# A change to a kernel

A Trainium2 kernel in Tile. Each change is traced through the code before it is run; then its result is given, and at the end why.

## The inputs

The reference program's inputs, by name, type and shape:

~~~text
x: float32 [8, 56, 56, 192]
L0_conv_p_w: float32 [576, 192]
L0_conv_p_b: float32 [576]
L0_conv_q_w: float32 [576, 192]
L0_conv_q_b: float32 [576]
L0_conv_v_w: float32 [576, 192]
L0_conv_v_b: float32 [576]
L0_conv_o_w: float32 [192, 576]
L0_conv_o_b: float32 [192]
L0_conv_slope: float32 [1, 576]
L0_conv_t1_w0: float32 [32, 1]
L0_conv_t1_b0: float32 [32]
L0_conv_t1_ws: float32 [3, 32, 32]
L0_conv_t1_bs: float32 [3, 32]
L0_conv_t1_wo: float32 [576, 32]
L0_conv_t1_bo: float32 [576]
L0_conv_t2_w0: float32 [32, 1]
L0_conv_t2_b0: float32 [32]
L0_conv_t2_ws: float32 [3, 32, 32]
L0_conv_t2_bs: float32 [3, 32]
L0_conv_t2_wo: float32 [576, 32]
L0_conv_t2_bo: float32 [576]
L1_conv_p_w: float32 [576, 192]
L1_conv_p_b: float32 [576]
L1_conv_q_w: float32 [576, 192]
L1_conv_q_b: float32 [576]
L1_conv_v_w: float32 [576, 192]
L1_conv_v_b: float32 [576]
L1_conv_o_w: float32 [192, 576]
L1_conv_o_b: float32 [192]
L1_conv_slope: float32 [1, 576]
L1_conv_t1_w0: float32 [32, 1]
L1_conv_t1_b0: float32 [32]
L1_conv_t1_ws: float32 [3, 32, 32]
L1_conv_t1_bs: float32 [3, 32]
L1_conv_t1_wo: float32 [576, 32]
L1_conv_t1_bo: float32 [576]
L1_conv_t2_w0: float32 [32, 1]
L1_conv_t2_b0: float32 [32]
L1_conv_t2_ws: float32 [3, 32, 32]
L1_conv_t2_bs: float32 [3, 32]
L1_conv_t2_wo: float32 [576, 32]
L1_conv_t2_bo: float32 [576]
L2_conv_dw_kernel: float32 [7, 7, 1, 192]
L2_conv_dw_bias: float32 [192]
L2_conv_ln_gamma: float32 [192]
L2_conv_ln_beta: float32 [192]
L2_conv_w0: float32 [192, 768]
L2_conv_b0: float32 [768]
L2_conv_w1: float32 [768, 192]
L2_conv_b1: float32 [192]
L2_conv_gamma: float32 [192]
L3_conv_Wq: float32 [192, 192]
L3_conv_Wk: float32 [192, 192]
L3_conv_Wv: float32 [192, 192]
L3_conv_Wfc: float32 [192, 192]
L3_conv_bfc: float32 [192]
L3_conv_pos_embedding: float32 [13, 13]
~~~

## The kernel

This version passes the check below. Parts that the changes do not touch are left out, as marked.

~~~python
import math
from contextlib import ExitStack
import numpy as np
import concourse.bacc as bacc
import concourse.bass as bass
import concourse.tile as tile
from concourse import mybir
from concourse.bass_utils import run_bass_kernel_spmd
from concourse.masks import make_identity
F32 = mybir.dt.float32
AF = mybir.ActivationFunctionType
ALU = mybir.AluOpType
AX = mybir.AxisListType
PSUM = bass.MemoryType.PSUM
DRAM = bass.MemoryType.DRAM
B, H, W, C = 8, 56, 56, 192
T = H * W
HALF = [slice(0, 64), slice(64, 128)]
CH = 96
TT = 448
NT = T // TT
D1 = 576
DC = 64
GN_EPS = 1e-5
def view(ap, offset, dims):
    return bass.AP(ap.tensor, ap.offset + offset, [ap.ap[0], *dims])
def chunked(ap):
    return ap.rearrange("(k p) t -> p k t", p=CH)
class Net:
    def __init__(self, ctx, tc, dram, inputs):
        self.tc, self.nc, self.dram, self.inp = tc, tc.nc, dram, inputs
        nc = self.nc
        self.const = ctx.enter_context(tc.tile_pool(name="const", bufs=1))
        self.ident = self.const.tile([128, 128], F32, name="ident")
        make_identity(nc, self.ident)
        self.pmat = self.const.tile([128, 6, 128], F32, name="pmat")
        nc.sync.dma_start(self.pmat, inputs["pmat"])
        self.gneps = self.const.tile([128, 1], F32, name="gneps")
        nc.gpsimd.memset(self.gneps, GN_EPS)
    def gn_apply(self, out, x, gn, b, k):
        self.nc.vector.tensor_scalar(
            out, x, gn[:, k, b, 0:1], gn[:, k, b, 1:2], ALU.mult, ALU.add
        )
    def pair_gn_tile(self, name):
        return self.const.tile([128, B // 2, 3, 2], F32, name=name)
    def pair_gn_finish(self, pool, st, gn, j):
        nc = self.nc
        mv = pool.tile([128, 3, 2], F32, name="gn_mv", bufs=2)
        for k in range(3):
            nc.vector.bn_aggr(mv[:, k, :], st[:, k].rearrange("p t s -> p (t s)"))
        def grouped(v):
            ps = self.bank2()[:, 0]
            for m, o, i, n in (
                (0, 0, 0, 2), (1, 0, 2, 1), (2, 1, 2, 1), (3, 2, 2, 1), (4, 2, 0, 1), (5, 2, 1, 1)
            ):
                nc.tensor.matmul(
                    ps[:, o : o + n],
                    self.pmat[:, m, :],
                    v[:, i : i + n],
                    start=m == 0,
                    stop=m == 5,
                )
            return ps[:, :3]
        mean = pool.tile([128, 3], F32, name="gn_mean", bufs=2)
        nc.vector.tensor_copy(mean, grouped(mv[:, :, 0]))
        dev = pool.tile([128, 3], F32, name="gn_dev", bufs=2)
        nc.vector.tensor_sub(dev, mv[:, :, 0], mean)
        nc.vector.tensor_mul(dev, dev, dev)
        nc.vector.tensor_add(dev, dev, mv[:, :, 1])
        std = pool.tile([128, 3], F32, name="gn_std", bufs=2)
        nc.scalar.activation(std, grouped(dev), AF.Sqrt, bias=self.gneps)
        nc.vector.reciprocal(gn[:, j, :, 0], std)
        nc.vector.scalar_tensor_tensor(
            gn[:, j, :, 1], mean, -1.0, gn[:, j, :, 0], ALU.mult, ALU.mult
        )
    def load_pair(self, to, xs, j, tok):
        self.nc.sync.dma_start(to, xs[j, :, :, tok].rearrange("k p t -> p k t"))
    def store_pair(self, xs, j, tok, of):
        self.nc.gpsimd.dma_start(xs[j, :, :, tok].rearrange("k p t -> p k t"), of)
    def store_samples(self, xs, j, tok, of):
        for s in range(2):
            self.nc.gpsimd.dma_start(xs[j + 4 * s, 0:128, tok], of[:, s, :])
            self.nc.gpsimd.dma_start(xs[j + 4 * s, 128:C, tok], of[HALF[s], 2, :])
    def decay_tables(self, L, p, tables):
        nc, inp = self.nc, self.inp
        tv = p.tile([32, 111], F32, name="tv", bufs=1)
        nc.sync.dma_start(tv, inp["tvec"])
        pows = []
        for c in range(5):
            m = min(128, D1 - 128 * c)
            sl = p.tile([128, 1], F32, name="sl")
            nc.sync.dma_start(sl[:m], inp[f"{L}_slope"][128 * c : 128 * c + m, :])
            nc.vector.tensor_scalar(sl[:m], sl[:m], 0.0, 1.0, ALU.max, ALU.min)
            nc.vector.tensor_scalar(sl[:m], sl[:m], 1.0 - 0.95, 0.95, ALU.mult, ALU.add)
            pw = p.tile([128, 64], F32, name="pw", bufs=5)
            nc.gpsimd.memset(pw[:m, 0:1], 1.0)
            n = 1
            while n < 64:
                nc.vector.tensor_scalar(
                    pw[:m, n : 2 * n], pw[:m, 0:n], sl[:m], None, ALU.mult
                )
                n *= 2
                if n < 64:
                    sq = p.tile([128, 1], F32, name="sl")
                    nc.vector.tensor_mul(sq[:m], sl[:m], sl[:m])
                    sl = sq
            pows.append(pw)
        for d in range(2):
            t = f"{L}_t{d + 1}"
            w0 = p.tile([32, 2], F32, name="w0")
            nc.sync.dma_start(w0[:, 0:1], inp[f"{t}_w0"])
            nc.sync.dma_start(w0[:, 1:2], inp[f"{t}_b0"])
            ws = p.tile([32, 3, 32], F32, name="ws")
            nc.sync.dma_start(ws, inp[f"{t}_ws"])
            bs = p.tile([32, 3], F32, name="bs")
            nc.sync.dma_start(bs, inp[f"{t}_bs"])
            wo = p.tile([32, D1], F32, name="wo")
            nc.sync.dma_start(wo, inp[f"{t}_wo"])
            bo = p.tile([128, 5], F32, name="bo")
            nc.sync.dma_start(bo, inp[f"{t}_bo"])
            h = p.tile([32, 111], F32, name="h")
            nc.vector.tensor_scalar(h, tv, w0[:, 0:1], w0[:, 1:2], ALU.mult, ALU.add)
            nc.vector.tensor_scalar(h, h, 0.0, None, ALU.max)
            for i in range(3):
                hp = self.bank2()[:32, 0, :111]
                nc.tensor.matmul(hp, ws[:, i, :], h, start=True, stop=True)
                h = p.tile([32, 111], F32, name="h")
                nc.vector.tensor_scalar(h, hp, bs[:, i : i + 1], 0.0, ALU.add, ALU.max)
            for c in range(5):
                m = min(128, D1 - 128 * c)
# ... lines 131 to 134 left out
                a = p.tile([128, 112], F32, name="a")
                nc.gpsimd.memset(a[:m, 111:112], 0.0)
                back = view(pows[c][:m], 55, [[-1, 55]])
                for lo, hi, dec in ((0, 55, back), (55, 111, pows[c][:m, 0:56])):
                    nc.vector.scalar_tensor_tensor(
                        view(a[:m], 110 - lo, [[-1, hi - lo]]),
                        ap[:m, lo:hi],
                        bo[:m, c : c + 1],
                        dec,
                        ALU.add,
                        ALU.mult,
                    )
                nc.sync.dma_start(tables[d][128 * c : 128 * c + m, :], a[:m])
    def input_stats(self, xs, gn, j0, p):
        nc = self.nc
        for j in (j0, j0 + 1):
            st = self.tp.tile([128, 3, 14, 6], F32, name="st", bufs=2)
            for t in range(NT):
                x = p.tile([128, 3, TT], F32, name="x", bufs=7)
                self.load_pair(x, xs, j, slice(t * TT, (t + 1) * TT))
                for k in range(3):
                    nc.vector.bn_stats(st[:, k, t, :], x[:, k, :])
            self.pair_gn_finish(self.tp, st[:, :, :NT], gn, j)
    def tno_qv(self, L, j0, xs, gn, qv):
        nc, p, inp = self.nc, self.tp, self.inp
        GT = 256
        wb = p.tile([128, 3, 2 * D1], F32, name="wq", bufs=1)
# ... lines 162 to 164 left out
        def load(g):
            t0, n = g * GT, min(GT, T - g * GT)
            x = p.tile([128, 2, 3, GT], F32, name="t6")
            of = xs[j0 : j0 + 2, :, :, t0 : t0 + n].rearrange("j k p t -> p (j k) t")
            nc.sync.dma_start(x[:, :, :, :n].rearrange("p j k t -> p (j k) t"), of)
            return x, t0, n
        def normalize(x, t0, n):
            for j in range(2):
                for k in range(3):
                    nc.scalar.activation(
                        x[:, j, k, :n],
                        x[:, j, k, :n],
                        AF.Identity,
                        bias=gn[:, j0 + j, k, 1:2],
                        scale=gn[:, j0 + j, k, 0:1],
                    )
        def unit(x, s, m, c0, n, z):
            pps = [(c, min(256, n - c), self.bank2()) for c in range(0, n, 256)]
            for part in range(2):
                for c, k, pp in pps:
                    for j in range(2):
                        for b in range(2):
                            rows = HALF[b] if part else slice(0, 128)
                            nc.tensor.matmul(
                                pp[:m, b, 256 * j : 256 * j + k],
                                x[rows, j, 2 if part else b, s : s + m],
                                w[rows, part, c0 + c : c0 + c + k],
                                start=part == 0 and j == 0,
                                stop=part == 1 and j == 1,
                            )
            for c, k, pp in pps:
                nc.vector.tensor_add(
                    z[:m, c : c + k, :],
                    view(pp[:m], 0, [[1, k], [256, 4]]),
                    view(bias[:m], c0 + c, [[1, k], [0, 4]]),
                )
        def multiply(m, n, z, at, c0):
            k = n // 128
            for f in stores:
                f()
            prod = p.tile([128, 4, DC * 4], F32, name="t4")
            half = z[:m, :n, :].rearrange("p (n h c) b -> p n h (c b)", h=2, c=DC)
            nc.vector.tensor_mul(prod[:m, :k], half[:, :, 0], half[:, :, 1])
            n0 = c0 // 128
            stores[:] = [
                lambda: nc.sync.dma_start(
                    qv[2 * n0 : 2 * n0 + 2 * k, at : at + m, :].rearrange("n t e -> t n e"),
                    prod[:m, :k].rearrange("p n (h e) -> p (n h) e", h=2),
                )
            ]
        stores = []
        groups = -(-T // GT)
        loaded = [load(0), load(1)]
        normalize(*loaded[0])
        late = None
        for g in range(groups):
            x, t0, n = loaded.pop(0)
            for s in range(0, n, 128):
                m = min(128, n - s)
                for c0 in range(0, 2 * D1, 512):
                    k = min(512, 2 * D1 - c0)
                    z = p.tile([128, 512, 4], F32, name="t8")
                    unit(x, s, m, c0, k, z)
                    nc.scalar.activation(z[:m, :k, :], z[:m, :k, :], AF.Silu)
                    if late is not None:
                        multiply(*late)
                    late = (m, k, z, t0 + s, c0)
                    if c0 == 0 and s == 0 and g + 2 < groups:
                        loaded.append(load(g + 2))
                    if c0 == 512 and s + 128 >= n and g + 1 < groups:
                        normalize(*loaded[0])
                    yield 5.3 * k / 512
        multiply(*late)
        stores[0]()
    def tno_toeplitz(self, j0, tables, qv, o):
        nc, p = self.nc, self.tz
        PR = H // 2
        def load(n):
            blk, d = divmod(n, 2)
            q = p.tile([128, H, 128], F32, name="q", bufs=2)
            if d == 0:
                for half, eng in ((0, nc.sync), (1, nc.scalar)):
                    of = qv[2 * blk + half, :T].rearrange("(h w) e -> w h e", w=W)
                    eng.dma_start(q[64 * half : 64 * half + W], of)
            else:
                of = qv[2 * blk : 2 * blk + 2].rearrange("n (h w) e -> (n h) (w e)", w=W)
                nc.scalar.dma_start(q.rearrange("p i e -> p (i e)"), of)
            return q
        def matrices(n):
            blk, d = divmod(n, 2)
            tab = tables[d]
            for half in range(2):
                at = tab.offset + (blk * DC + 32 * half) * 112
                src = bass.AP(tab.tensor, at, [[1, H], [112, 32], [1, H]])
                to = self.tms[n % 2][64 * half : 64 * half + H, : 32 * H]
                nc.scalar.dma_start(to.rearrange("p (c w) -> p c w", w=H), src)
        def along(n, q, ot, g):
            tm = self.tms[n % 2]
            pt = self.bank2()
            for j in range(4):
                c = 4 * g + j
                for s in range(2):
                    for r in range(2):
                        rows = slice(64 * r, 64 * r + 56)
                        nc.tensor.matmul(
                            pt[64 * s : 64 * s + 64, r, j * 112 : (j + 1) * 112],
# ... lines 271 to 279 left out
        def turned(d, ot, s, r, i0, n):
            pz = self.bank2().rearrange("p k (i q) -> p (k i) q", q=128)
            for i in range(n):
                at = (r * PR + i0 + i) * 128
                nc.tensor.transpose(pz[:, i, :120], ot[:120, at : at + 128], self.ident[:120, :120])
            if d == 0:
                to = view(s, r * T + i0 * W + 55, [[W, n], [PR * W, 2], [-1, W]])
                nc.vector.tensor_copy(to, view(pz, 0, [[128, n], [64, 2], [1, 56]]))
            else:
                to = view(s, r * T + 55 * W + i0, [[-W, H], [PR, 2], [1, n]])
                nc.vector.tensor_add(to, to, view(pz, 0, [[1, 56], [64, 2], [128, n]]))
        def store(blk, s, half):
            for b in range(4):
                part, row = divmod(blk * DC + 32 * half, 128)
                if part < 4:
                    part += b // 2 * 4
                else:
                    part, row = 8, row + b // 2 * 64
                to = o[j0 + b % 2, part, row : row + 32, :]
                nc.gpsimd.dma_start(to, s[32 * b : 32 * b + 32, half, :])
        NS = 2 * (D1 // DC)
        loaded = []
        for n in range(2):
            loaded.append(load(n))
            matrices(n)
        late = []
        for n in range(NS):
            blk, d = divmod(n, 2)
            q = loaded.pop(0)
            ot = p.tile([128, 2 * PR * 128], F32, name="ot", bufs=1)
            if d == 0:
                s = p.tile([128, 2, T], F32, name="s", bufs=1)
            for g in range(8):
                along(n, q, ot, g)
                if g % 4 == 3:
                    if g == 7 and n + 2 < NS:
                        loaded.append(load(n + 2))
                        matrices(n + 2)
                    yield 3.2
                    for f in late:
                        store(*f)
                    late = []
            for u in range(8):
                turned(d, ot, s, u // 4, u % 4 * 7, 7)
                if u % 4 == 3:
                    yield 3.2
                    for f in late:
                        store(*f)
                    late = [(blk, s, u // 4)] if d == 1 else []
        for f in late:
            store(*f)
    def tno_out(self, L, j0, xs, gn, o, ys, gn_next):
        nc, p, inp = self.nc, self.tp, self.inp
        N = 224
        wo = p.tile([128, 2 * D1 + 5 * C + 7], F32, name="wo", bufs=1)
        pw = wo[:, : 2 * D1].rearrange("p (k c) -> p k c", k=2)
        ow = wo[:, 2 * D1 : 2 * D1 + 5 * C].rearrange("p (k c) -> p k c", k=5)
        pb, ob = wo[:, 2 * D1 + 5 * C : -2], wo[:, -2:]
        for to, name in ((pw, "pw"), (ow, "ow"), (pb, "pb"), (ob, "ob")):
            nc.sync.dma_start(to, inp[f"{L}_{name}"])
        def load(j, t):
            tok = slice(t * N, (t + 1) * N)
            x6 = p.tile([128, 2, 3, N], F32, name="t6")
            self.load_pair(x6[:, 0], xs, j, tok)
            s = p.tile([128, 9, N], F32, name="t8")
            nc.sync.dma_start(s, o[j, :, :, tok].rearrange("k p t -> p k t"))
            return x6, s
        def normalize(j, x6):
            for k in range(3):
                nc.vector.tensor_scalar(
                    x6[:, 1, k, :],
                    x6[:, 0, k, :],
                    gn[:, j, k, 0:1],
                    gn[:, j, k, 1:2],
                    ALU.mult,
                    ALU.add,
                )
        def step(now, before, after):
            if now:
                xn, s = now[2][:, 1], now[3]
                gs = [self.bank2() for i in range(2)]
            if before:
                g = before[3]
            P = self.bank2()
            po2, rem = P[:, 0, 256 : 256 + N], P[:, 1, 256 : 256 + N]
            mm = nc.tensor.matmul
            if now:
                for c in range(4):
                    for b in range(2):
                        mm(
                            gs[c // 2][:, b, c % 2 * 256 : c % 2 * 256 + N],
                            pw[:, 0, 128 * c : 128 * c + 128],
                            xn[:, b],
                            start=c % 2 == 0,
                            stop=False,
                        )
            if before:
                for b in range(2):
                    for c in range(4):
                        mm(P[:, b, :N], ow[:, c, 0:128], g[:, 4 * b + c], start=c == 0, stop=False)
            if now:
                for c in range(4):
                    for b in range(2):
                        mm(
                            gs[c // 2][:, b, c % 2 * 256 : c % 2 * 256 + N],
                            pw[HALF[b], 1, 128 * c : 128 * c + 128],
                            xn[HALF[b], 2],
                            start=False,
                            stop=c % 2 == 1,
                        )
            if before:
                for b in range(2):
                    mm(P[:, b, :N], ow[HALF[b], 4, 0:128], g[HALF[b], 8], start=False, stop=b == 1 and not now)
            if now:
                for b in range(2):
                    mm(rem[HALF[b]], pw[:, 0, 512:D1], xn[:, b], start=not before, stop=False)
            if before:
                for c in range(4):
                    for b in range(2):
                        mm(po2[HALF[b]], ow[:, c, 128:C], g[:, 4 * b + c], start=False, stop=False)
            for b in range(2):
                if now:
                    mm(rem[HALF[b]], pw[HALF[b], 1, 512:D1], xn[HALF[b], 2], start=False, stop=True)
                if before:
                    e = 1 - b
                    mm(po2[HALF[e]], ow[HALF[e], 4, 128:C], g[HALF[e], 8], start=False, stop=True)
            if now:
                for i in range(2):
                    pg = p.tile([128, 2, 2, N], F32, name="t4")
                    for c in range(2):
                        nc.scalar.activation(
                            pg[:, c],
                            view(gs[i], c * 256, [[512, 2], [1, N]]),
                            AF.Silu,
                            bias=pb[:, 2 * i + c : 2 * i + c + 1],
                        )
                    to = view(s, 2 * i * N, [[N, 2], [4 * N, 2], [1, N]])
                    nc.vector.tensor_mul(to, to, pg)
            if after:
                normalize(*after)
            if before:
                j, t, x6, g, st = before
                x, y = x6[:, 0], g[:, 0:3]
                nc.vector.scalar_tensor_tensor(
                    y[:, 0:2], P[:, :, :N], ob[:, 0:1], x[:, 0:2], ALU.add, ALU.add
                )
                nc.vector.scalar_tensor_tensor(y[:, 2], po2, ob[:, 1:2], x[:, 2], ALU.add, ALU.add)
            if now:
                pg = p.tile([128, N], F32, name="t4")
                nc.scalar.activation(pg, rem, AF.Silu, bias=pb[:, 4:5])
                nc.vector.tensor_mul(s[:, 8], s[:, 8], pg)
            if before:
                for k in range(3):
                    nc.vector.bn_stats(st[:, k, t, :], y[:, k, :])
                self.store_pair(ys, j, slice(t * N, (t + 1) * N), y)
                if t == T // N - 1:
                    self.pair_gn_finish(p, st, gn_next, j)
        tiles = [(j, t) for j in (j0, j0 + 1) for t in range(T // N)]
        before = None
        ahead = load(*tiles[0])
        normalize(j0, ahead[0])
        for n, (j, t) in enumerate(tiles):
            if t == 0:
                st = p.tile([128, 3, T // N, 6], F32, name="st", bufs=2)
            now = (j, t, *ahead, st)
            after = None
            if n + 1 < len(tiles):
                ahead = load(*tiles[n + 1])
                after = tiles[n + 1][0], ahead[0]
            step(now, before, after)
            before = now
            yield 10.7
        step(None, before, None)
    def tno_layers(self, x0, x1, x2, gn):
        tc, nc = self.tc, self.nc
        LS = ("L0", "L1")
        tables = [
            [self.dram.tile([D1, 112], F32, name=f"{L}_tab{d}") for d in range(2)] for L in LS
        ]
        qvs = {
            j0: self.dram.tile([D1 // 32, 64 * W, 128], F32, name=f"qv{j0}") for j0 in (0, 2)
        }
        o = [self.dram.tile([B // 2, 9, 128, T], F32, name=f"{L}_sum") for L in LS]
        x = (x0, x1, x2)
        with ExitStack() as ctx:
            self.tp = ctx.enter_context(tc.tile_pool(name="tp", bufs=3))
            ps = ctx.enter_context(tc.tile_pool(name="tn_ps", bufs=4, space=PSUM))
            self.bank2 = lambda: ps.tile([128, 2, 512], F32, name="bank2")
            Q = lambda i, j0: self.tno_qv(LS[i], j0, x[i], gn[i], qvs[j0])
            O = lambda i, j0: self.tno_out(LS[i], j0, x[i], gn[i], o[i], x[i + 1], gn[i + 1])
            TZ = lambda i, j0: self.tno_toeplitz(j0, tables[i], qvs[j0], o[i])
            QT, OT, TT_ = 25 * 2.25 * 5.3, 28 * 10.7, 72 * 3.2
            def weave(lane, steps=None, lo=0.04, hi=0.92):
                total, done, given = sum(t for _, t in lane), 0.0, 0.0
                for gen, _ in lane:
                    for dt in gen:
                        done += dt
                        want = (done / total - lo) / (hi - lo) * TT_
                        while steps is not None and given < want:
                            more = next(steps, None)
                            if more is None:
                                break
                            given += more
                for more in steps or ():
                    pass
            with tc.tile_pool(name="tab", bufs=2) as tab:
                self.input_stats(x0, gn[0], 0, tab)
                self.decay_tables("L0", tab, tables[0])
                first = Q(0, 0)
                for n in range(20):
                    next(first)
                self.input_stats(x0, gn[0], 2, tab)
                none = tab.tile([112, 512], F32, name="none", bufs=1)
                nc.gpsimd.memset(none, 0.0)
                for qv in qvs.values():
                    to = qv[:, T:].rearrange("n (p k) e -> p n (k e)", p=112)
                    nc.gpsimd.dma_start(to, view(none, 0, [[0, D1 // 32], [1, 512]]))
                self.decay_tables("L1", tab, tables[1])
                weave([(first, QT)])
            self.tz = ctx.enter_context(tc.tile_pool(name="tz", bufs=1))
            self.tms = []
            for i in range(2):
                tm = self.tz.tile([120, 32 * H + 8], F32, name=f"tm{i}")
                nc.gpsimd.memset(tm, 0.0)
                self.tms.append(tm)
            weave([(Q(0, 2), QT)], TZ(0, 0))
            weave([(O(0, 0), OT), (Q(1, 0), QT)], TZ(0, 2))
            weave([(O(0, 2), OT), (Q(1, 2), QT)], TZ(1, 0))
            weave([(O(1, 0), OT)], TZ(1, 2))
            weave([(O(1, 2), OT)])
    def convnext(self, L, xs, gn, ys, gn_next, gnd):
        nc, tc, inp = self.nc, self.tc, self.inp
        PR = H // 2
        PO = PR + 1
        with ExitStack() as outer:
            p0 = outer.enter_context(tc.tile_pool(name="cn", bufs=1))
            one = lambda name, shape: p0.tile(shape, F32, name=name)
            w0 = one("w0", [128, 2, 768])
            nc.sync.dma_start(w0, inp[f"{L}_w0"])
            b0 = one("b0", [128, 6])
            nc.sync.dma_start(b0, inp[f"{L}_b0"])
            w1 = one("w1", [128, 6, C])
            nc.sync.dma_start(w1, inp[f"{L}_w1"].rearrange("(c p) e -> p c e", p=128))
            vec = one("vec", [128, 2, 4])
            nc.sync.dma_start(vec, inp[f"{L}_vec"])
            nc.vector.tensor_mul(vec[:, :, 3:4], vec[:, :, 3:4], vec[:, :, 2:3])
            dwb = one("dwb", [112, C])
            nc.sync.dma_start(dwb, inp[f"{L}_dwb"])
            eps = one("eps", [128, 1])
            nc.gpsimd.memset(eps, 1e-6)
            y = one("y", [112, PO, 2, 2 * C])
            def conv(j0):
                with tc.tile_pool(name="cv", bufs=2) as p, tc.tile_pool(
                    name="cv_ps", bufs=2, space=PSUM
                ) as ps:
                    def tokens(part):
                        n = 1 if part else 2
                        xts = [p.tile([112, PO, DC, 4], F32, name="xt") for i in range(n)]
                        for xt in xts:
                            nc.gpsimd.memset(xt[:, 0], 0.0)
                        for t in range(NT):
                            tok = slice(t * TT, (t + 1) * TT)
                            x = p.tile([128, 4, TT], F32, name="x")
                            for j in range(2):
                                for s in range(2):
                                    if part and s == 0:
                                        nc.sync.dma_start(x[:, j, :], xs[j0 + j, 2, :, tok])
                                    elif not part:
                                        nc.sync.dma_start(x[:, 2 * j + s, :], xs[j0 + j, s, :, tok])
                            for i in range(2 * n):
                                j, k = (i, 2) if part else (i // 2, i % 2)
                                nc.scalar.activation(
                                    x[:, i, :],
                                    x[:, i, :],
                                    AF.Identity,
                                    bias=gn[:, j0 + j, k, 1:2],
                                    scale=gn[:, j0 + j, k, 0:1],
                                )
                            for i in range(0, 4, 2):
                                pt = ps.tile([112, 2, 512], F32, name="pt")
                                for r in range(2):
                                    for k in range(2 * n):
# ... lines 562 to 565 left out
                                        )
                                for k, xt in enumerate(xts):
                                    to = xt[:, 4 * t + i + 1 : 4 * t + i + 3]
                                    of = view(pt, 64 * k, [[512, 2], [1, DC], [64 * n, 4]])
                                    if k:
                                        nc.scalar.copy(to, of)
                                    else:
                                        nc.vector.tensor_copy(to, of)
                        return xts
                    def block(c0, xt):
                        for g in range(0, DC, 8):
                            pc = ps.tile([112, 8, 128], F32, name="pc")
                            for i in range(8):
                                c = c0 + g + i
                                if i % 4 == 0:
                                    cm = p.tile([128, 4, 4, 112], F32, name="cm", bufs=4)
                                    nc.sync.dma_start(
                                        cm.rearrange("p c k w -> p (c k w)"), inp[f"{L}_cm"][c // 4]
                                    )
                                for n, k in enumerate((1, 2, 0, 3)):
                                    m0, m1 = 2 if k == 0 else 0, min(PO, PR + 2 - k)
                                    nc.tensor.matmul(
                                        pc[:, i, 4 * m0 : 4 * m1],
                                        cm[:112, i % 4, k, :],
                                        xt[:, m0 - 1 + k : m1 - 1 + k, g + i, :],
                                        start=n == 0 and i % 4 == 0,
                                        stop=n == 3 and i % 4 == 3,
                                    )
                            c = c0 + g
                            gap, at = (64, c) if c >= 128 else (256, c)
                            nc.vector.tensor_add(
                                view(y, at, [[2 * C, 2 * PO], [gap, 2], [1, 8]]),
# ... lines 598 to 605 left out
            def mlp(j0):
                with tc.tile_pool(name="ml", bufs=2) as p, tc.tile_pool(
                    name="ml_ps", bufs=1, space=PSUM
                ) as ps:
                    self.bank2 = lambda: ps.tile([128, TT], F32, name="pp", bufs=4)[:, None, :]
                    mv = p.tile([112, PO, 4, 2], F32, name="mv", bufs=1)
                    rstd = p.tile([112, PO, 4], F32, name="rstd", bufs=1)
                    ych = y.rearrange("p m j c -> p m (j c)")
                    def stats(m0, m1):
                        for m in range(m0, m1):
                            for b in range(4):
                                st = p.tile([112, 6], F32, name="ln_st", bufs=4)
                                nc.vector.bn_stats(st, ych[:, m, b * C : (b + 1) * C])
                                nc.vector.bn_aggr(mv[:, m, b, :], st)
                        nc.scalar.activation(
                            rstd[:, m0:m1, :], mv[:, m0:m1, :, 1], AF.Sqrt, bias=eps[:112]
                        )
                        nc.vector.reciprocal(rstd[:, m0:m1, :], rstd[:, m0:m1, :])
                    def normalize(m):
                        for b in range(4):
                            v = ych[:, m, b * C : (b + 1) * C]
                            nc.vector.tensor_scalar(
                                v, v, mv[:, m, b, 0:1], rstd[:, m, b : b + 1], ALU.subtract, ALU.mult
                            )
                    def channels(t, j):
                        z = p.tile([128, 3, TT], F32, name="z")
                        for k in range(3):
                            pz = ps.tile([128, 512], F32, name="pz")
                            at = slice(128 * k, 128 * k + 128)
                            for i in range(4):
                                nc.tensor.transpose(
                                    pz[:, i * 112 : (i + 1) * 112], y[:, 4 * t + i, j, at], self.ident[:112, :112]
                                )
                            lo = 0 if t else W
                            bs = dict(bias=vec[:, k % 2 if k < 2 else 0, 1:2], scale=vec[:, k % 2 if k < 2 else 0, 0:1])
                            nc.scalar.activation(z[:, k, lo:], pz[:, lo:TT], AF.Identity, **bs)
                            if t == 0:
                                pz = ps.tile([128, 512], F32, name="pz")
                                nc.tensor.transpose(pz[:, :112], y[:, PR, j, at], self.ident[:112, :112])
                                nc.scalar.activation(z[:, k, :W], pz[:, :W], AF.Identity, **bs)
                        return z
                    Z = (0, 2, 1)
                    def expand(t, j, z):
                        h = p.tile([128, 2, 6, TT], F32, name="h")
                        for n in range(3):
                            flip = n % 2
                            cs = (2 * n, 2 * n + 1)
                            phs = {(c, s): ps.tile([128, TT], F32, name="pp", bufs=4) for c in cs for s in range(2)}
                            for part in (1, 0) if flip else (0, 1):
                                for c in cs:
                                    for s in range(2):
                                        rows = HALF[s] if part else slice(0, 128)
                                        nc.tensor.matmul(
                                            phs[c, s],
                                            w0[rows, part, 128 * c : 128 * c + 128],
                                            z[rows, Z[2 if part else s], :],
                                            start=part == flip,
                                            stop=part != flip,
                                        )
                            for c in cs:
                                for s in range(2):
                                    nc.scalar.activation(h[:, s, c, :], phs[c, s], AF.Gelu, bias=b0[:, c : c + 1])
                        return h
                    def pieces(t):
                        return [(0, (8 * t - 1) * W, TT)] if t else [(0, 55 * W, W), (W, 0, TT - W)]
                    def contract(t, j, h, st):
                        x = p.tile([128, 3, TT], F32, name="x")
                        for to, at, n in pieces(t):
                            self.load_pair(x[:, :, to : to + n], xs, j, slice(at, at + n))
                        po = [ps.tile([128, TT], F32, name=f"po{k}") for k in range(3)]
                        for s in range(2):
# ... lines 677 to 685 left out
                        o = p.tile([128, 3, TT], F32, name="o")
# ... lines 687 to 692 left out
                        for k in range(3):
                            nc.vector.bn_stats(st[:, k, t, :], o[:, k, :])
                        for of, at, n in pieces(t):
                            self.store_samples(ys, j, slice(at, at + n), o[:, :, of : of + n])
                        if t == NT - 1:
                            self.pair_gn_finish(p, st, gn_next, j)
                            for s in range(2):
                                at = (j + 4 * s) * C
# ... lines 701 to 704 left out
                    sts = [p.tile([128, 3, NT, 6], F32, name=f"st{j}", bufs=1) for j in range(2)]
                    pending = None
                    for t in range(NT):
                        for m in ([PR] if t == 0 else []) + list(range(4 * t, 4 * t + 4)):
                            normalize(m)
                        for j in range(2):
                            z = channels(t, j)
                            now = (t, j0 + j, expand(t, j, z), sts[j])
                            if t == 0 and j == 0:
                                stats(8, PR)
                            if pending is not None:
                                contract(*pending)
                            pending = now
                    contract(*pending)
            for j0 in range(0, B // 2, 2):
                conv(j0)
                mlp(j0)
    def attention(self, L, xs, gnd, ys, vd):
        nc, tc, inp = self.nc, self.tc, self.inp
        HT = T // 8
        ST = HT // 4
        HR = HT * 6
        WR = 49
        NG = 3
        with tc.tile_pool(name="at", bufs=2) as p, tc.tile_pool(
            name="at_ps", bufs=4, space=PSUM
        ) as ps:
            one = lambda name, shape: p.tile(shape, F32, name=name, bufs=1)
            bank2 = lambda: ps.tile([128, 2, 512], F32, name="bank2")
            gn = one("gn", [CH, 2, B, 2])
            for b in range(B):
                nc.sync.dma_start(gn[:, :, b, :], chunked(gnd[b * C : (b + 1) * C, :]))
            ws = []
            for n in ("Wq", "Wk", "Wv"):
                w = one(n, [CH, 2, C])
                nc.sync.dma_start(w, chunked(inp[f"{L}_{n}"]))
                ws.append(w)
            wfc = one("wfc", [128, 6, C])
            for i in range(4):
# ... lines 744 to 754 left out
            NE = 5
            ering = []
            for i in range(NE):
                e = one(f"e{i}", [128, 2, 8, 64])
                nc.gpsimd.memset(e, 0.0)
                ering.append(e)
            count = [0]
            def project(b, hh):
                raw = p.tile([CH, 2, 4, 7, W], F32, name="raw", bufs=3)
                for i in range(4):
                    r = 14 * i + 7 * hh + 3
                    for a, n in ((0, 7),) if r + 7 <= H else ((0, H - r), (H - r, 7 - H + r)):
                        at = (r + a) % H * W
                        nc.sync.dma_start(
                            raw[:, :, i, a : a + n, :].rearrange("p k h w -> p k (h w)"),
                            chunked(xs[b])[:, :, at : at + n * W],
                        )
                xr = p.tile([CH, 2, 4 * 7, W], F32, name="xr", bufs=1)
                rw = raw.rearrange("p k i h w -> p k (i h) w")
                for k in range(2):
                    for c, n, c2 in ((3, 53, 0), (0, 3, 53)):
                        to, of = xr[:, k, :, c2 : c2 + n], rw[:, k, :, c : c + n]
                        if k == 0:
                            self.gn_apply(to, of, gn, b, k)
                        else:
                            nc.scalar.activation(
# ... lines 781 to 784 left out
                v = p.tile([128, 4, 24, 32], F32, name="v", bufs=2)
                for i in range(4):
# ... lines 787 to 796 left out
                    vs = p.tile([ST, 2, 2 * C], F32, name="vs", bufs=3)
# ... lines 798 to 812 left out
                for m in range(2):
                    yield
                    f = p.tile([128, HR + 16], F32, name=f"f{m}", bufs=2)
# ... lines 816 to 839 left out
            def scores(hh, g, i, qf, kf):
# ... lines 841 to 866 left out
                mx = p.tile([128, 16], F32, name="mx", bufs=6)
# ... lines 868 to 870 left out
                sm = p.tile([128, 16], F32, name="sm", bufs=6)
# ... lines 872 to 875 left out
            def weighted(g, es, v, ot):
                po = bank2()
                for i in range(2):
# ... lines 879 to 886 left out
                    et = p.tile([113, 8, 113], F32, name="et", bufs=3)
# ... lines 888 to 910 left out
            def out(b, hh, raw, ot):
# ... lines 912 to 931 left out
                for i in range(4):
                    r = 14 * i + 7 * hh + 3
                    for a, n in ((0, 7),) if r + 7 <= H else ((0, H - r), (H - r, 7 - H + r)):
# ... lines 935 to 938 left out
                        )
            def step(gen):
                try:
                    next(gen)
                except StopIteration as end:
                    return end.value
                return None
# ... lines 946 to 951 left out
            for n, (b, hh) in enumerate(units):
# ... lines 953 to 955 left out
                ot = p.tile([128, HR], F32, name="ot")
# ... lines 957 to 972 left out
def acts(dram, name, shape=(C, T)):
    return [dram.tile(list(shape), F32, name=f"{name}_{b}") for b in range(B)]
def _col5(v):
    return np.concatenate([v, np.zeros(64, v.dtype)]).reshape(5, 128).T
def pairs(x):
    a, b = x[: B // 2], x[B // 2 :]
    return np.stack([a[:, :128], b[:, :128], np.concatenate([a[:, 128:], b[:, 128:]], 1)], 1)
# ... lines 980 to 1005 left out
    at = np.arange(W)
# ... lines 1007 to 1023 left out
def attention_arrays(L, g):
    a = {f"{L}_{n}": g(n) for n in ("Wq", "Wk", "Wv", "Wfc")}
    a[f"{L}_bfc"] = g("bfc").reshape(2, CH).T
    at = np.arange(49)
    by = at[None] // 7 - at[:, None] // 7 + 6, at[None] % 7 - at[:, None] % 7 + 6
    pos = np.zeros((128, 49), np.float32)
    pos[0:49] = pos[64:113] = g("pos_embedding")[by]
    a[f"{L}_pos"] = pos
    return a
def masks():
    off = np.float32(-1e30)
    at = np.arange(49)
    parted = lambda late: np.where(late[:, None] == late[None], np.float32(0.0), off)
    lower, right = parted(at // 7 >= 4), parted(at % 7 >= 4)
    m = np.zeros((128, 3, 8, 49), np.float32)
    m[0:49, 1, 7] = right
    m[64:113, 2] = lower[:, None]
    return m
# ... lines 1042 to 1044 left out
    at = np.arange(128)
# ... lines 1046 to 1056 left out
def kernel(**inputs):
# ... lines 1058 to 1069 left out
    inp = {
        n[3:]: nc.dram_tensor(n, a.shape, F32, kind="ExternalInput").ap() for n, a in arrays.items()
    }
    out = nc.dram_tensor("out", (B, C, T), F32, kind="ExternalOutput").ap()
    with tile.TileContext(nc) as tc, ExitStack() as ctx:
        dram = ctx.enter_context(tc.tile_pool(name="dram", bufs=1, space=DRAM))
        net = Net(ctx, tc, dram, inp)
        gn = [net.pair_gn_tile(f"gn{i}") for i in range(4)]
        gnd = dram.tile([B * C, 2], F32, name="gnd")
        x0 = inp["x"]
        x1, x2 = (dram.tile([B // 2, 3, 128, T], F32, name=f"x{i}") for i in (1, 2))
        x3 = dram.tile([B, C, T], F32, name="x3")
# ... lines 1082 to 1089 left out
~~~

## The check

Each version is built for the chip and then run in the instruction-level simulator with its race detector on. The run must end, and the outputs must be finite and agree with the reference within bounds. A version can fail by a data race, a semaphore race, a deadlock, NaN or inf, wrong values, a read of memory that it has not written, or a refusal by the build. The simulator fills memory that was never written with NaN and refuses most reads of bytes that still belong to an earlier tile. Tile gives a tile its slot at its first write; tiles of one tag take their slots in the order in which the code first writes them, while other ready work may be reordered; a deadlock over slots is found when the kernel is built. The race detector takes semaphore waits and drains, with what follows from them, as order. Queue order serves between TensorE's matmuls and transposes, except in the row-tile case below; on another engine it does not order a compute instruction's write after an earlier compute instruction's read, whatever the distance. It also counts as data races, when nothing orders them, two engines on one PSUM bank and 32-partition quadrant, reads included; two matmuls from different row tiles of one tiling mode into one bank and quadrant; and two Pool instructions in which different Q7 cores both read or both write the same 16 partitions, the cores being counted from each operand's start partition. A wait on an engine's compute instruction covers its earlier compute instructions. Most reads of SBUF or PSUM bytes last written under another tensor's name are refused, padding included.

## Change 1, to the kernel above

~~~diff
--- before.py
+++ after.py
@@ -214,7 +214,9 @@
             ]
         stores = []
         groups = -(-T // GT)
-        loaded = [load(0), load(1)]
+        loaded = [load(0)]
+        yield 0.0
+        loaded.append(load(1))
         normalize(*loaded[0])
         late = None
         for g in range(groups):
@@ -337,26 +339,24 @@
         pb, ob = wo[:, 2 * D1 + 5 * C : -2], wo[:, -2:]
         for to, name in ((pw, "pw"), (ow, "ow"), (pb, "pb"), (ob, "ob")):
             nc.sync.dma_start(to, inp[f"{L}_{name}"])
-        def load(j, t):
-            tok = slice(t * N, (t + 1) * N)
-            x6 = p.tile([128, 2, 3, N], F32, name="t6")
-            self.load_pair(x6[:, 0], xs, j, tok)
+        def load_x(j, t):
+            x = p.tile([128, 3, 2 * N], F32, name="t6")
+            self.load_pair(x, xs, j, slice(t * N, (t + 2) * N))
+            return x
+        def load_s(j, t):
             s = p.tile([128, 9, N], F32, name="t8")
-            nc.sync.dma_start(s, o[j, :, :, tok].rearrange("k p t -> p k t"))
-            return x6, s
-        def normalize(j, x6):
+            nc.sync.dma_start(s, o[j, :, :, t * N : (t + 1) * N].rearrange("k p t -> p k t"))
+            return s
+        def normalize(j, x):
+            xn = p.tile([128, 3, N], F32, name="t4")
             for k in range(3):
                 nc.vector.tensor_scalar(
-                    x6[:, 1, k, :],
-                    x6[:, 0, k, :],
-                    gn[:, j, k, 0:1],
-                    gn[:, j, k, 1:2],
-                    ALU.mult,
-                    ALU.add,
+                    xn[:, k, :], x[:, k, :], gn[:, j, k, 0:1], gn[:, j, k, 1:2], ALU.mult, ALU.add
                 )
+            return xn
         def step(now, before, after):
             if now:
-                xn, s = now[2][:, 1], now[3]
+                xn, s = now[5], now[3]
                 gs = [self.bank2() for i in range(2)]
             if before:
                 g = before[3]
@@ -415,11 +415,10 @@
                         )
                     to = view(s, 2 * i * N, [[N, 2], [4 * N, 2], [1, N]])
                     nc.vector.tensor_mul(to, to, pg)
-            if after:
-                normalize(*after)
+            xn = normalize(*after) if after else None
             if before:
-                j, t, x6, g, st = before
-                x, y = x6[:, 0], g[:, 0:3]
+                j, t, x, g, st, _ = before
+                y = g[:, 0:3]
                 nc.vector.scalar_tensor_tensor(
                     y[:, 0:2], P[:, :, :N], ob[:, 0:1], x[:, 0:2], ALU.add, ALU.add
                 )
@@ -434,19 +433,28 @@
                 self.store_pair(ys, j, slice(t * N, (t + 1) * N), y)
                 if t == T // N - 1:
                     self.pair_gn_finish(p, st, gn_next, j)
+            return xn
         tiles = [(j, t) for j in (j0, j0 + 1) for t in range(T // N)]
         before = None
-        ahead = load(*tiles[0])
-        normalize(j0, ahead[0])
+        x2 = load_x(*tiles[0])
+        s = load_s(*tiles[0])
+        yield 0.0
+        xn = normalize(j0, x2[:, :, :N])
         for n, (j, t) in enumerate(tiles):
             if t == 0:
                 st = p.tile([128, 3, T // N, 6], F32, name="st", bufs=2)
-            now = (j, t, *ahead, st)
+            x = x2[:, :, t % 2 * N : t % 2 * N + N]
+            now = (j, t, x, s, st, xn)
             after = None
             if n + 1 < len(tiles):
-                ahead = load(*tiles[n + 1])
-                after = tiles[n + 1][0], ahead[0]
-            step(now, before, after)
+                if t % 2 == 0 and n + 2 < len(tiles):
+                    x2_next = load_x(*tiles[n + 2])
+                s = load_s(*tiles[n + 1])
+                if t % 2:
+                    x2 = x2_next
+                at = (t + 1) % 2 * N
+                after = tiles[n + 1][0], x2[:, :, at : at + N]
+            xn = step(now, before, after)
             before = now
             yield 10.7
         step(None, before, None)
@@ -469,11 +477,16 @@
             O = lambda i, j0: self.tno_out(LS[i], j0, x[i], gn[i], o[i], x[i + 1], gn[i + 1])
             TZ = lambda i, j0: self.tno_toeplitz(j0, tables[i], qvs[j0], o[i])
             QT, OT, TT_ = 25 * 2.25 * 5.3, 28 * 10.7, 72 * 3.2
-            def weave(lane, steps=None, lo=0.04, hi=0.92):
+            def weave(lane, steps=None, after=None, lo=0.04, hi=0.92):
+                lane = [*lane, *([(after, 0)] if after else [])]
                 total, done, given = sum(t for _, t in lane), 0.0, 0.0
-                for gen, _ in lane:
+                for n, (gen, t) in enumerate(lane[: -1 if after else None]):
+                    end = done + 0.9 * t
                     for dt in gen:
                         done += dt
+                        if done > end and n + 1 < len(lane):
+                            next(lane[n + 1][0])
+                            end = math.inf
                         want = (done / total - lo) / (hi - lo) * TT_
                         while steps is not None and given < want:
                             more = next(steps, None)
@@ -495,18 +508,17 @@
                     to = qv[:, T:].rearrange("n (p k) e -> p n (k e)", p=112)
                     nc.gpsimd.dma_start(to, view(none, 0, [[0, D1 // 32], [1, 512]]))
                 self.decay_tables("L1", tab, tables[1])
-                weave([(first, QT)])
+                lanes = [[(first, QT)], [(Q(0, 2), QT)], [(O(0, 0), OT), (Q(1, 0), QT)]]
+                lanes += [[(O(0, 2), OT), (Q(1, 2), QT)], [(O(1, 0), OT)], [(O(1, 2), OT)]]
+                weave(lanes[0], after=lanes[1][0][0])
             self.tz = ctx.enter_context(tc.tile_pool(name="tz", bufs=1))
             self.tms = []
             for i in range(2):
                 tm = self.tz.tile([120, 32 * H + 8], F32, name=f"tm{i}")
                 nc.gpsimd.memset(tm, 0.0)
                 self.tms.append(tm)
-            weave([(Q(0, 2), QT)], TZ(0, 0))
-            weave([(O(0, 0), OT), (Q(1, 0), QT)], TZ(0, 2))
-            weave([(O(0, 2), OT), (Q(1, 2), QT)], TZ(1, 0))
-            weave([(O(1, 0), OT)], TZ(1, 2))
-            weave([(O(1, 2), OT)])
+            for n, tz in enumerate((TZ(0, 0), TZ(0, 2), TZ(1, 0), TZ(1, 2), None)):
+                weave(lanes[n + 1], tz, lanes[n + 2][0][0] if tz else None)
     def convnext(self, L, xs, gn, ys, gn_next, gnd):
         nc, tc, inp = self.nc, self.tc, self.inp
         PR = H // 2
~~~

### Trace

1. Hunks in order.
 - tno_qv: `loaded = [load(0)]`, `yield 0.0`, then `load(1)`. Tags wq and t6, read of xs.
 - tno_out loads: load_x takes 448 tokens into t6, load_s takes 224 tokens of `o` into t8, normalize writes a new t4 tile.
 - step: xn comes from `now[5]`, and the next xn is returned.
 - tno_out driver: first load_x and load_s, then `yield 0.0`, then normalize; x is the half of x2 chosen by t % 2, and x2_next is the next pair.
 - weave: at 90% of a generator's cost it calls `next` once on the following generator, including one from the next weave.
 - tno_layers: the lanes become a list, and each weave gets the first generator of the next lane as `after`.

2. The tno_out halves. Trip n=0, t=0: x is x2[:, :, 0:224]; load_x(tiles[2]) makes x2_next; `at` = 224, so after reads the second half. Trip t=1: x is the second half, x2 becomes x2_next, `at` = 0, so t=2 is prepared. At j0, t=13 the switch goes to the pair loaded at t=12 through tiles[14] = (j0+1, 0). At n=26, n+2=28 is not below 28, so no new pair is loaded by load_x; n=27 has no after. Token range at t=12 ends at 14·224 = 3136 = T. Indices close.

3. Shapes. t6 was 2·3·256 = 1536 floats in tno_qv, and load_x needs 3·448 = 1344. t4 is at most 4·256 = 1024, and xn needs 672. No growth. xn[HALF[b], 2] keeps the partitions of the old view, so the matmul row tiles do not change. The normalize inputs are SBUF with [P,1] scalars, legal on VectorE.

4. Does t4 lock with three slots? Order of first writes in a step: pg0, pg1, next xn, pg for rem. Current xn is last read by matmuls that come before all of these and need none of the new tiles. pg0 is released by its own tensor_mul. The next xn occupies one slot, and the rem pg takes a released one. No cycle.

5. Does t6 lock? On an even trip of tno_out the old pair (`before` at t-1), the current pair and the new load are three. If an early Q tile holds one as well, the new load waits for the old pair, whose last reader is this step's scalar_tensor_tensor on `x`, which does not need the new load. Closed. For t8 with one tile held early, tno_qv keeps z and the late z, two, plus one held: three.

6. When does the early `next` happen? QT = 25·2.25·5.3 = 298.125. Weave 0 runs `first` after 20 nexts, the first of which is now the 0.0 yield, so 19 real ones: six triples of 11.925 plus 5.3 = 76.85. The remainder is 221.3, below end = 268.3, so the prologue of Q(0,2) is not called there. It starts normally in weave 1; the wq slot overlap does not arise.

7. Weave 1: lane Q(0,2), steps TZ(0,0), after O(0,0). Here total = 298.125 and end = 268.31. Unit 22 starts at 262.35; its first yield gives 267.65, not above end; its second gives 272.95, above end. There the code runs `next(lane[n + 1][0])` before computing the new `want`. t6 then holds groups 11 and 12, one slot free, so O's load_x fits.

8. How far has TZ(0,0) been traced then? The last want used done = 267.65: fraction 0.8978, (0.8978 − 0.04)/0.88 = 0.9748, times 72·3.2 = 230.4 gives 224.6. Nexts: 224.6/3.2 = 70.2, so 71 nexts. Is that enough for all stores?

9. TZ yields four times per n, for 18 values of n. n=17 (blk 8, d=1) has yields 69 and 70 in the along loop, 71 after u=3, 72 after u=7. `late = [(blk, s, u // 4)]` for half 0 is set only after yield 71 resumes. That store is issued after yield 72 resumes, on the 73rd next; half 1 goes in the final `for f in late: store(*f)`. After 71 nexts neither store of blk 8 has been traced.

10. What does blk 8 write? divmod(8·64 + 32·half, 128) = (4, 0) or (4, 32); part is not below 4, so part = 8 and rows 0..63, plus 64 for b // 2. These are o[j0 + b % 2, 8, :, :], all 128 rows for j 0 and 1. No other block reaches part 8.

11. What does the prologue of O(0,0) read? `nc.sync.dma_start(s, o[j, :, :, t * N : (t + 1) * N].rearrange(...))` with j=0, t=0: all nine parts, tokens 0..223, part 8 included. It stands before `yield 0.0`, so it is in this call. `o` for L0 is a fresh DRAM tile `L0_sum`, whose only writer is store in TZ. Could dependency tracking repair this? Tracking follows the order in which code traces accesses: this read precedes the part 8 writes, so those writes are made to wait for the read, not the reverse. The old code called load only after weave 1 had run `for more in steps or (): pass`. The read therefore takes bytes never written, on every schedule.

12. Does the NaN matter further? s[:, 8] is multiplied by pg in step, then enters the `ow[HALF[b], 4, ...]` matmuls. It is consumed, so NaN would spread into x1 if the read itself were not stopped.

13. Remaining weaves. Weave 2 calls Q(1,0) at yield 26 of O(0,0); its load reads x1 j=0,1 tokens 0..255, whose stores for j=1, t=0 and 1 have been traced by trip 16. Closed. O(0,2) is called at (299.6 + 272.95)/597.7 = 0.958; the previous want at 0.949 exceeded 230.4, so TZ(0,2) was exhausted. Closed; weave 3 is alike.

14. Weave 4: lane O(1,0), after O(1,2). The call comes at yield 26; the last want used 25/28 = 0.893, giving 223.3, 70 nexts. L1_sum part 8 for j=2 is again unwritten. The new wo tile waits for the old one's readers, none of which needs it, so that is only delay. The elided lines of along and tno_qv do not bear on this.

15. Weighing. Slots and shapes hold. The certain fault is the early load_s in weave 1, taking o[0, 8, :, 0:224] before any store to it, and repeated in weave 4. No unordered pair results, since the later store is held behind the read. The forecast is a read of never-written DRAM; the same event could instead be reported as NaN.

Verdict before the run: it reads memory that it has not written, or goes out of bounds (chance of passing: 4 in 100).

### Result

The version produced NaN or inf.

~~~text
NonfiniteError: L0_sum_91 has 28672 nan elements, 11.11111111111111%
~~~

## Trying a fix

Step 11 found this fault: 28672 = 128·224 elements of `L0_sum` are part 8 of the first `load_s`, one ninth of 9·128·224. That load must follow the drain of TZ, so it belongs after `yield 0.0`; this also mends weave 4.

~~~diff
--- before.py
+++ after.py
@@ -438,6 +438,6 @@
         before = None
         x2 = load_x(*tiles[0])
+        yield 0.0
         s = load_s(*tiles[0])
-        yield 0.0
         xn = normalize(j0, x2[:, :, :N])
         for n, (j, t) in enumerate(tiles):
~~~

The generator resumes only in its own lane turn, when the earlier weave has exhausted its TZ and both part 8 stores are traced. The early call keeps the weights and `load_x`, whose x0 or x1 tokens are already written. No t8 tile is held early, so t8 pressure falls. The remaining risk is the single wo slot in weave 4: its new DMAs wait for steps 26 and 27, which need no new t6 tile. Chance of passing: 87 in 100.

The patched version passed the check.

The run confirms that moving the first `load_s` below `yield 0.0` ends the fault; it was not run on a chip. The patch cures it in weaves 1 and 4, giving up the early start of that load. Draining TZ before the early `next` would mend it too. The forecast's "wait for steps 26 and 27" falls short: the closing `step(None, before, None)` also reads the old `wo`. No run tested weave 4 alone.

## Why change 1 failed

The rule that decides is that dependencies follow traced order: a store traced after the read waits for it, never the reverse. It comes from the language's description of access tracking. Before the change, `for more in steps or ()` finished TZ before the next lane's first load was traced. No chip run is shown, but the failing program would load whatever bytes that DRAM held and multiply them into the output.

The trace in hindsight. The cause was reached, but the event was named differently: step 15 has "The forecast is a read of never-written DRAM", while the run reported NaN elements, which the same step allowed as the alternative. Steps 8 to 11 decided it, and their counts hold. The message names no part; the count of nexts makes it part 8. Step 14's early call at yield 26, after 70 nexts, recounts correctly; the failing version stopped at `L0_sum_91`, so no run showed it alone, and the patched version moves that load as well. The deciding steps did not rest on left-out lines.

To carry over. When a change starts a generator's loads ahead of its turn, count how many steps of the producing generator have been traced at that call, and check that every store to the bytes those loads read, including any deferred in a list such as `late`, is among them.
